# A change to a kernel

A Trainium2 kernel in raw Bass. Each change is traced through the code before it is run; then its result is given, and at the end why.

## The inputs

From the reference program:

~~~python
kernel_name = 'mk_cond_seq_d4_seqx_r8_e497c7'
~~~

The reference program's inputs, by name, type and shape:

~~~text
x: float32 [4, 256, 128]
cond_1024: float32 [4, 128]
mask_BxSxSx11_ik0: int32 [4, 256, 256, 11]
L0_cond_W_mod: float32 [128, 768]
L0_cond_b_mod: float32 [768]
L0_cond_W_qkv: float32 [128, 3072]
L0_cond_W_out: float32 [1024, 128]
L0_cond_b_out: float32 [128]
L0_cond_W1: float32 [128, 512]
L0_cond_b1: float32 [512]
L0_cond_W2: float32 [512, 128]
L0_cond_b2: float32 [128]
L1_cond_W_self: float32 [128, 256]
L1_cond_b_self: float32 [128]
L1_cond_w_bias: float32 [11]
L1_cond_b_bias: float32 []
L1_cond_Wq: float32 [2, 128, 128]
L1_cond_bq: float32 [2, 128]
L1_cond_Wk: float32 [2, 128, 128]
L1_cond_bk: float32 [2, 128]
L1_cond_Wout: float32 [2, 16, 8, 128]
L1_cond_bout: float32 [2, 128]
L2_cond_ln_g: float32 [128]
L2_cond_ln_b: float32 [128]
L2_cond_Wg: float32 [128, 128]
L2_cond_bg: float32 [128]
L2_cond_Wb: float32 [128, 128]
L2_cond_bb: float32 [128]
L2_cond_Wqkv: float32 [384, 128]
L2_cond_bqkv: float32 [384]
L2_cond_Wp: float32 [128, 128]
L2_cond_bp: float32 [128]
L2_cond_W1: float32 [512, 128]
L2_cond_b1: float32 [512]
L2_cond_W2: float32 [128, 512]
L2_cond_b2: float32 [128]
L3_cond_Wqkv: float32 [128, 384]
L3_cond_Wproj: float32 [128, 128]
L3_cond_bproj: float32 [128]
L3_cond_W1: float32 [128, 512]
L3_cond_b1: float32 [512]
L3_cond_W2: float32 [512, 128]
L3_cond_b2: float32 [128]
L3_cond_g1: float32 [128]
L3_cond_be1: float32 [128]
L3_cond_g2: float32 [128]
L3_cond_be2: float32 [128]
L3_cond_Wada: float32 [128, 768]
L3_cond_bada: float32 [768]
~~~

## The kernel

This version passes the check below. Parts that the changes do not touch are left out, as marked.

~~~python
import math
from contextlib import ExitStack
import concourse.bass as bass
from concourse import mybir
ALU = mybir.AluOpType
ACT = mybir.ActivationFunctionType
AX_X = mybir.AxisListType.X
F32 = mybir.dt.float32
BF16 = mybir.dt.bfloat16
I32 = mybir.dt.int32
B, T, D = 4, 256, 128
ROOMS = 2
H_ROOMS = 3
NT = T // 128
H = 16
# ... lines 16 to 21 left out
MASKED = -1.0e30
EPS = 1e-5
W0_COLS = dict(mod=6 * D, v=H * DH0, out=8 * D, w1=FF, w2=FF)
W1_COLS = dict(self_v=D, self_q=D, q=2 * D, k=2 * D, out=2 * D)
W2_COLS = dict(gamma=D, beta=D, q=D, k=D, v=D)
W3_COLS = dict(q=D, k=D, v=D, w1=FF, w2=FF, ada=6 * D)
VEC_COLS = dict(mods=14, b_out0=1, b2_0=1, b1_0=4, b_self=1, bq1=2, bk1=2, bout1=2,
                ln_g=1, ln_b=1, bq2=1, bk2=1, bp=1, bproj=1, b2_3=1, b1_3=4, g1=1, be1=1, g2=1, be2=1, cond=4)
def columns(widths):
    at, out = 0, {}
    for name, n in widths.items():
        out[name] = (at, at + n)
        at += n
    return out, at
W0_AT, W0_N = columns(W0_COLS)
W1_AT, W1_N = columns(W1_COLS)
W2_AT, W2_N = columns(W2_COLS)
W3_AT, W3_N = columns(W3_COLS)
VEC_AT, VEC_N = columns(VEC_COLS)
# ... lines 41 to 46 stand in the diff
PV_LAG = ST_LAG + 2
O_LAG = PV_LAG + 1
STEPS = H + O_LAG + 1
PT_RING = 3
EXP_LN_SET = "natural_log_exp_and_others"
GELU_SET = "gelu_and_others"
PARTS = 3
SLOTS = PARTS * PARTS
HEADS_PER_O = {0: 2, 2: 4, 3: 4}
EXP_SCALE = {0: float(DH0) ** -0.5, 2: 1.0, 3: float(DH) ** -0.5}
L1_UNITS = 2 * NT
L1_LAG = 5
ATTENTIONS = [(layer, b) for layer in (0, 2, 3) for b in range(B)]
HEAVY = [phase for layer, b in ATTENTIONS for phase in ([("gv", b)] if layer == 0 else []) + [("attention", layer, b)]]
def before(layer, b):
    return [("norm", "0a", b)] if layer == 0 else [("norm", f"{layer}a", b), ("qkv", layer, b)]
def after(layer, b):
    return {0: [("norm", "0b", b), ("mlp", 0, b), ("layer1", b)], 2: [("norm", "2b", b)],
            3: [("norm", "3b", b), ("mlp", 3, b)]}[layer]
LIGHT = before(0, 0) + before(0, 1) + [("edges", b) for b in range(B)]
# ... lines 67 to 74 stand in the diff
O_BASE = {a: sum(H // HEADS_PER_O[x[0]] for x in ATTENTIONS[:n]) for n, a in enumerate(ATTENTIONS)}
NORMS = [p for p in LIGHT if p[0] == "norm"]
NORMS_TO_H = [p for p in NORMS if p[1] != "2b"]
X_UPDATES = [p for p in LIGHT if p[0] in ("project", "mlp", "layer1") or p[:2] == ("norm", "2b")]
QKVS = [p for p in LIGHT if p[0] == "qkv"]
MLPS = [p for p in LIGHT if p[0] == "mlp"]
def x_before(phase):
    earlier = [p for p in LIGHT[:LIGHT.index(phase)] if p in X_UPDATES and p[-1] == phase[-1]]
    return X_UPDATES.index(earlier[-1]) + 1 if earlier else 0
def x_after(*phase):
    return X_UPDATES.index(phase) + 1
def h_after(name, b):
# ... lines 87 to 98 stand in the diff
    def can_start(phase):
        name, *args = phase
        if name == "gv":
            return ("norm", "0a", *args) in ended
        if name == "attention":
            layer, b = args
            n = ATTENTIONS.index((layer, b))
            if n >= ROOMS and ("project", *ATTENTIONS[n - ROOMS]) not in ended:
                return False
            return ticks.get(("gv", b), 0) >= 2 if layer == 0 else ended.get(("qkv", layer, b), step) + STACK_TICKS <= step
        if name == "project":
            return ("attention", *args) in ended
        if name == "norm" and args[0] == "0a":
            return args[1] < H_ROOMS or ("attention", 0, args[1] - H_ROOMS) in ended
        if name == "qkv":
# ... lines 114 to 119 stand in the diff
                    last is None or last[0] == "gv" or ticks.get(last, 0) > SCORE_TICKS))):
                tick(phase)
            last = phase
        for _ in range(LIGHT_TICKS):
            phase = next((p for p in LIGHT if p not in ended), None)
            if phase and (phase in ticks or can_start(phase)):
# ... lines 126 to 138 stand in the diff
def s_plan():
    plan = []
    def gv(b):
        for n in range(H // 2):
# ... lines 143 to 157 stand in the diff
S_PLAN = s_plan()
S_BANK_OF = {key: n % 2 for n, key in enumerate(S_PLAN)}
def o_at(layer, i):
    v, n = i - O_LAG, HEADS_PER_O[layer]
    return v // n if 0 <= v < H and v % n == n - 1 else None
def work_plan():
# ... lines 164 to 170 stand in the diff
    def project(layer, b):
        plan.append(("proj", layer, b))
# ... lines 173 to 180 stand in the diff
        plan.append(("nz", b))
        yield
        yield
        plan.append(("sf", b))
        yield
        yield
        plan.extend([("q1", b), ("k1", b)])
        yield
        plan.append(("v1", b))
        yield
        yield
        for i in range(L1_UNITS + L1_LAG):
            if 0 <= i - 5 < L1_UNITS:
                plan.append(("y1", i - 5, b))
            if i < L1_UNITS:
                plan.append(("s1", i, b))
            if 0 <= i - 4 < L1_UNITS:
                plan.append(("wT", i - 4, b))
            yield
    def qkv(layer, b):
        plan.extend([("qk", layer, b), ("v", layer, b)])
        yield
    walk(dict(norm=norm, project=project, mlp=mlp, layer1=layer1, qkv=qkv))
    return {key: n for n, key in enumerate(plan)}
WORK = work_plan()
def cond_seq_kernel(nc, x_t, adj, w0, wqk0, w1, w2, w3, wp2, wproj3, vecs, rows, out_t):
    with ExitStack() as ctx:
# ... lines 208 to 274 left out
        room4 = sb("room4", [128, L1_UNITS * H * NG])
        aff = room4[:, :].rearrange("p (i h m) -> p i h m", i=L1_UNITS, h=H)
# ... lines 277 to 283 left out
        amax = sb("amax", [128, L1_UNITS, H])
        asum = sb("asum", [128, L1_UNITS, H])
        arec = sb("arec", [128, L1_UNITS, H])
# ... lines 287 to 302 left out
        def col(at, name, i=0, n=1):
            return vec[:, VEC_AT[name][0] + i:VEC_AT[name][0] + i + n]
        with nc.Block() as block:
            @block.sync
            def _(sp):
# ... lines 308 to 322 left out
            def _(pool):
# ... lines 324 to 364 left out
            def _(act):
# ... lines 366 to 371 left out
            def _(dve):
# ... lines 373 to 412 left out
            def _(pe):
# ... lines 414 to 458 left out
        stack_zero = sem("stack_zero")
# ... lines 460 to 468 left out
        pairsum_ready = sem("pairsum_ready")
# ... lines 470 to 474 left out
        cond_step = sem("cond_step")
# ... lines 476 to 482 left out
        aff_biased = sem("aff_biased")
        amax_ready = sem("amax_ready")
        aff_shifted = sem("aff_shifted")
# ... lines 486 to 488 left out
        wgt_ready = sem("wgt_ready")
# ... lines 490 to 500 left out
        def wait_free(pe, key):
            if WORK[key] >= 2:
                signal, value = read_by[in_order[WORK[key] - 2]]
                pe.wait_ge(signal, value)
        def s_bank(*key):
            return psum[:, S_BANK + S_BANK_OF[key], :]
        def wait_s_bank_free(pe, *key):
            at = S_PLAN.index(key)
            if at >= 2:
                kind, n, *b = S_PLAN[at - 2]
                reader, of_batch = {"s": (max_done, 0), "mT": (mT_ready, 0), "G": (g_ready, H // 2),
                                    "V by act": (v_by_act, NT), "V by dve": (v_by_dve, NT)}[kind]
# ... lines 513 to 515 left out
        with nc.Block() as block:
            @block.sync
            def _(sp):
# ... lines 519 to 529 left out
                for a, (_, layer, b) in enumerate(QKVS):
                    r = b % ROOMS
                    if a >= ROOMS:
                        sp.wait_ge(stack_ready, 16 * 2 * SLOTS * (a - ROOMS + 1))
                    for p in range(PARTS):
                        sp.wait_ge((part1_ready, part2_ready, part3_ready)[p], (2, 1, 1)[p] * (a + 1))
                        sp.dma_start(scratch[r, p].rearrange("s f t -> f s t"), parts[:, r, p]
                                     ).then_inc(part_in_dram[p], 16)
                    sp.wait_ge(st_full, U_BASE[ATTENTIONS[B + a - ROOMS]] + H)
                    if a < ROOMS:
                        sp.wait_ge(stack_zero, 4 * (a + 1))
                    for p in range(PARTS):
                        sp.wait_ge(part_in_dram[p], 16 * (a + 1))
                        for s in range(2):
                            by_head = scratch[r, p, s].rearrange("(h d) t -> d h t", d=DH)
                            for o in range(PARTS):
                                n = PARTS * p + o if s == 0 else PARTS * o + p
                                sp.dma_start(stacks[DH * n:DH * n + DH, r, s], by_head).then_inc(stack_ready, 16)
                for b in range(B):
                    sp.wait_ge(x_ready, x_after("mlp", 3, b))
                    sp.dma_start(out_t[b], xT[:, b, :]).then_inc(out_stored, 16)
                sp.wait_ge(out_stored, 16 * B)
            @block.gpsimd
            def _(pool):
                sums, zeros, weights = [0], [0], [0]
                def attention(layer, b):
                    q0 = 128 if layer == 3 else 0
                    for i in range(STEPS):
                        yield
                        if 0 <= i - ST_LAG < H:
                            u = U_BASE[layer, b] + i - ST_LAG
                            pool.wait_ge(pt_ready, u + 1)
                            if u >= 2:
                                pool.wait_ge(pt_used, u - 1)
                            nc.gpsimd.tensor_tensor(pairsum[:, u % 2, q0:T], pt[:, u % PT_RING, q0:T],
                                                    pt[:, u % PT_RING, T:2 * T - q0], ALU.add
                                                    ).then_inc(pairsum_ready, 1)
                            sums[0] = u + 1
                        n = i - H - ST_LAG
                        if layer == 0 and b >= B - ROOMS and n >= 0:
                            pool.wait_ge(pairsum_ready, sums[0])
                            if weights[0]:
                                pool.wait_ge(wgt_ready, weights[0])
                            if n == 0:
                                pool.wait_ge(st_full, U_BASE[layer, b] + H)
                            nc.gpsimd.memset(big[64:128, b % ROOMS, n * H * T // 4:(n + 1) * H * T // 4], 0.0
                                             ).then_inc(stack_zero, 1)
                            zeros[0] += 1
                            pool.wait_ge(stack_zero, zeros[0])
                        yield
                def layer1(b):
                    first = L1_UNITS * b
                    for _ in range(7):
                        yield
                    for i in range(L1_UNITS + 4):
                        if i < L1_UNITS:
                            pool.wait_ge(aff_masked, first + i + 1)
                            if i == 0:
                                pool.wait_ge(cond_step, 7 * (b + 1))
                            t, d = i // 2, i % 2
                            bias = bias1[:, b, d, t * NG:(t + 1) * NG].unsqueeze(1).broadcast_to([128, H, NG])
                            nc.gpsimd.tensor_tensor(aff[:, i], aff[:, i], bias, ALU.add).then_inc(aff_biased, 1)
                        w = i - 1
                        if 0 <= w < L1_UNITS:
                            pool.wait_ge(amax_ready, first + w + 1)
                            pool.wait_ge(aff_biased, first + w + 1)
                            nc.gpsimd.tensor_tensor(aff[:, w], aff[:, w],
                                                    amax[:, w, :].unsqueeze(2).broadcast_to([128, H, NG]),
                                                    ALU.subtract).then_inc(aff_shifted, 1)
                        w = i - 3
                        if 0 <= w < L1_UNITS:
                            pool.wait_ge(arec_ready, first + w + 1)
                            if w >= 2:
                                wait_full(pool, ("wT", w - 2, b))
                            nc.gpsimd.tensor_tensor(wgt[:, w % 2, :, 0:NG], aff[:, w],
                                                    arec[:, w, :].unsqueeze(2).broadcast_to([128, H, NG]),
# ... lines 606 to 612 stand in the diff
                    n = NORMS.index(("norm", name, b))
                    yield
                    yield
                    act.wait_ge(mv_ready, NT * (n + 1))
                    nc.scalar.activation(lnv[:], mv[:, :, 1], ACT.Ln, bias=eps[:, 0:1]
                                         ).then_inc(lnv_ready, 1)
                    act.wait_ge(lnv_ready, n + 1)
                    nc.scalar.activation(rstd[:], lnv[:], ACT.Exp, scale=-0.5).then_inc(rstd_ready, 1)
                def gv(b):
                    act.wait_ge(h_ready, h_after("0a", b))
                    nc.scalar.copy(hTb[:, b % H_ROOMS], hT0[:, b % H_ROOMS]).then_inc(hb_ready, 1)
                    for n in range(H // 2):
                        yield
                        act.wait_ge(g_ready, H // 2 * b + n + 1)
                        nc.scalar.copy(gTb[:, b % ROOMS, 2 * n:2 * n + 2], gT[:, b % ROOMS, 2 * n:2 * n + 2]
                                       ).then_inc(gb_ready, 1)
                    for t in range(NT):
                        if b >= ROOMS:
                            act.wait_ge(pt_used, U_BASE[0, b - ROOMS] + H)
# ... lines 632 to 647 stand in the diff
                            if u >= PT_RING:
                                act.wait_ge(pt_used, u - PT_RING + 1)
                            nc.scalar.activation(pt[:, u % PT_RING, 0:width], psum[:, ST_BANK + u % 2, 0:width],
                                                 ACT.Exp, scale=EXP_SCALE[layer]).then_inc(pt_ready, 1)
                        o = o_at(layer, i)
                        if o is not None:
                            o += O_BASE[layer, b]
                            act.wait_ge(pt_used, U_BASE[layer, b] + i - O_LAG + 1)
                            if o >= 2:
                                act.wait_ge(o_done, o - 1)
                            nc.scalar.activation(rden[:, o % 2, :], psum[:, O_BANK + o % 2, T:2 * T],
                                                 ACT.Ln).then_inc(lnsum_ready, 1)
                            act.wait_ge(lnsum_ready, o + 1)
                            nc.scalar.activation(rden[:, o % 2, :], rden[:, o % 2, :], ACT.Exp, scale=-1.0,
                                                 bias=(lnd if layer == 2 else zero)[:, 0:1]).then_inc(rden_ready, 1)
                        yield
                def mlp(layer, b):
                    yield
                    nc.scalar.preload_act_table_set(GELU_SET)
                    for c in range(FC):
                        key = ("ff", layer, c // 2, b)
                        wait_full(act, key)
                        done = FC * MLPS.index(("mlp", layer, b)) + c + 1
# ... lines 671 to 675 left out
                def layer1(b):
                    first = L1_UNITS * b
                    for _ in range(3):
# ... lines 679 to 693 left out
                    for i in range(L1_UNITS + 4):
                        w = i - 2
                        if 0 <= w < L1_UNITS:
                            act.wait_ge(aff_shifted, first + w + 1)
                            nc.scalar.activation(aff[:, w], aff[:, w], ACT.Exp).then_inc(aff_exp, 1)
                        w = i - 4
                        if 0 <= w < L1_UNITS:
# ... lines 701 to 703 left out
                                wait_full(act, ("y1", w - 2, b))
                            nc.scalar.copy(wT[:, w % 2, :], bank(key)).then_inc(wT_ready, 1)
                            read_by[key] = (wT_ready, first + w + 1)
                        yield
                def qkv(layer, b):
                    a = QKVS.index(("qkv", layer, b))
                    yield
                    act.wait_ge(s_full, U_BASE[ATTENTIONS[B + a - ROOMS]] + H)
                    if a >= ROOMS:
                        for p in range(PARTS):
                            act.wait_ge(part_in_dram[p], 16 * (a - ROOMS + 1))
                    key = ("qk", layer, b)
                    wait_full(act, key)
                    for s, name in enumerate("qk"):
                        nc.scalar.activation(parts[:, b % ROOMS, 0, s], bank(key)[:, s * T:(s + 1) * T], ACT.Identity,
                                             bias=col(0, f"b{name}2") if layer == 2 else zero[:, 0:1]
                                             ).then_inc(part1_ready, 1)
                    yield
                    yield
# ... lines 723 to 729 stand in the diff
                xb_at = [0] * B
                def residual(b, x_updates, gb):
                    if x_updates:
                        dve.wait_ge(x_ready, x_updates)
                    else:
                        dve.wait_ge(x_loaded[b], 16)
                    xbs[0] += 1
                    xb_at[b] = xbs[0]
                    nc.vector.tensor_scalar(xb[:, b], xT[:, b], mod(gb, b), None, ALU.add).then_inc(xb_ready, 1)
                def gated(key, b, gate, x_updates):
                    wait_full(dve, key)
                    dve.wait_ge(xb_ready, xb_at[b])
                    nc.vector.scalar_tensor_tensor(out=xT[:, b], in0=bank(key)[:, 0:T], scalar=mod(gate, b),
                                                   in1=xb[:, b], op0=ALU.mult, op1=ALU.add
                                                   ).then_inc(x_ready, 1)
                    read_by[key] = (x_ready, x_updates)
                def norm(name, b):
                    sc = {"0a": SC0A, "0b": SC0B, "2a": SC2, "2b": SC2, "3a": SC3A, "3b": SC3B}[name]
                    gb = {"0a": GB0A, "0b": GB0B, "2a": GB2, "2b": SH2, "3a": GB3A, "3b": GB3B}[name]
                    n = NORMS.index(("norm", name, b))
                    tok, fm = ("tok", name, b), ("fm", name, b)
                    yield
                    wait_full(dve, tok)
                    for t in range(NT):
                        nc.vector.bn_stats(stats[:, t, :], bank(tok)[:, t * 128:(t + 1) * 128]
                                           ).then_inc(stats_ready, 1)
                    for t in range(NT):
                        dve.wait_ge(stats_ready, NT * n + t + 1)
                        nc.vector.bn_aggr(mv[:, t, :], stats[:, t, :]).then_inc(mv_ready, 1)
                    yield
                    yield
                    dve.wait_ge(rstd_ready, n + 1)
                    dve.wait_ge(mv_ready, NT * (n + 1))
                    for t in range(NT):
                        nc.vector.tensor_scalar(xn[:, t, :], bank(tok)[:, t * 128:(t + 1) * 128],
                                                mv[:, t, 0:1], rstd[:, t:t + 1], ALU.subtract, ALU.mult
# ... lines 766 to 773 stand in the diff
                        nc.vector.scalar_tensor_tensor(out=xT[:, b], in0=bank(fm)[:, 0:T], scalar=mod(sc, b),
                                                       in1=xb[:, b], op0=ALU.mult, op1=ALU.add
                                                       ).then_inc(x_ready, 1)
                        read_by[fm] = (x_ready, x_after("norm", "2b", b))
                    else:
                        if name == "0a" and b >= H_ROOMS:
                            dve.wait_ge(st_full, U_BASE[0, b - H_ROOMS] + H)
                        nc.vector.tensor_scalar(hT0[:, b % H_ROOMS] if name == "0a" else hL[:], bank(fm)[:, 0:T],
                                                mod(sc, b), mod(sc + 1, b),
                                                ALU.mult, ALU.add).then_inc(h_ready, 1)
                        read_by[fm] = (h_ready, h_after(name, b))
                    yield
                def gv(b):
                    for n in range(H // 2):
                        if b >= ROOMS and n == 0:
                            dve.wait_ge(st_full, U_BASE[0, b - ROOMS] + H)
                        dve.wait_ge(g_full, H // 2 * b + n + 1)
                        nc.vector.tensor_copy(gT[:, b % ROOMS, 2 * n:2 * n + 2], s_bank("G", n, b).rearrange(
# ... lines 792 to 797 stand in the diff
                        nc.vector.tensor_copy(v0[:, b % ROOMS, t, 512:1024], s_bank("V by dve", t, b)).then_inc(v_by_dve, 1)
                        yield
                def attention(layer, b):
                    for i in range(STEPS):
                        if i < H:
                            u = U_BASE[layer, b] + i
                            at = G_BASE[layer, b] + i // GH
                            g, j = at % 2, i % GH
                            bk = s_bank("s", u)
                            dve.wait_ge(s_full, u + 1)
                            if layer == 3:
                                nc.vector.tensor_reduce(negm[:, g, 0, j:j + 1], bk[:, 0:128], AX_X, ALU.max,
                                                        negate=True)
                                ins = nc.vector.tensor_reduce(negm[:, g, 1, j:j + 1], bk[:, 128:384], AX_X,
                                                              ALU.max, negate=True)
                            else:
                                ins = nc.vector.tensor_reduce(negm[:, g, :, j], bk.rearrange("p (q k) -> p q k", q=NT),
                                                              AX_X, ALU.max, negate=True)
                            ins.then_inc(max_done, 1)
                            if j == GH - 1:
                                dve.wait_ge(max_done, u + 1)
                                if at >= 2:
                                    dve.wait_ge(mT_full, at - 1)
                                hi, lo = m2[:, g, :, 0:GH], m2[:, g, :, GH:2 * GH]
                                nc.vector.tensor_copy(hi, negm[:, g]).then_inc(negm_hi, 1)
                                dve.wait_ge(negm_hi, at + 1)
                                nc.vector.tensor_tensor(lo, negm[:, g], hi, ALU.subtract).then_inc(m2_ready, 1)
                        yield
                        o = o_at(layer, i)
                        if o is not None:
                            c = o
                            o += O_BASE[layer, b]
                            dve.wait_ge(rden_ready, o + 1)
                            nc.vector.tensor_tensor(oT[:, b % ROOMS, c, :], psum[:, O_BANK + o % 2, 0:T],
                                                    rden[:, o % 2, :], ALU.mult).then_inc(o_done, 1)
                        yield
                def project(layer, b):
# ... lines 835 to 841 stand in the diff
                    adj_m = [adj_s[:, b % ROOMS, d].rearrange("p i (m l) -> p (i m) l", l=NL) for d in range(2)]
                    wb = wbias[:, 0:NL].unsqueeze(1).broadcast_to([128, NT * NG, NL])
                    dve.wait_ge(adj_loaded[b], 16 * 2 * NT)
                    for d in range(2):
                        yield
                        nc.vector.tensor_tensor(adj_w[:, d], adj_m[d], wb, ALU.mult).then_inc(adjw_ready, 1)
                    for d in range(2):
                        yield
                        nc.vector.tensor_reduce(cond1[:, d], adj_m[d], AX_X, ALU.add).then_inc(cond_step, 1)
                    for d in range(2):
                        yield
                        dve.wait_ge(adjw_ready, 2 * b + d + 1)
                        nc.vector.tensor_reduce(vb1[:, d], adj_w[:, d], AX_X, ALU.add).then_inc(cond_step, 1)
                    yield
                    dve.wait_ge(cond_step, 7 * b + 4)
                    nc.vector.tensor_scalar(keep1[:, b], cond1[:], 0.0, None, ALU.is_gt).then_inc(cond_step, 1)
                    dve.wait_ge(cond_step, 7 * b + 5)
                    nc.vector.tensor_scalar(cond1[:], keep1[:, b], 1.0, -NEG, ALU.subtract, ALU.mult
                                            ).then_inc(cond_step, 1)
# ... lines 861 to 865 left out
                def layer1(b):
                    first = L1_UNITS * b
# ... lines 868 to 898 left out
                    for i in range(L1_UNITS + L1_LAG):
                        w = i - 5
                        if 0 <= w < L1_UNITS:
# ... lines 902 to 905 left out
                            if w:
                                dve.wait_ge(y1_sum, first + w)
                            nc.vector.tensor_tensor(sfb[:, t * 128:(t + 1) * 128], bank(key)[:, 0:128],
                                                    sfb[:, t * 128:(t + 1) * 128], ALU.add).then_inc(y1_sum, 1)
                            read_by[key] = (y1_sum, first + w + 1)
                        if i < L1_UNITS:
# ... lines 912 to 916 left out
                            read_by["s1", i, b] = (aff_masked, first + i + 1)
                        w = i - 1
                        if 0 <= w < L1_UNITS:
                            dve.wait_ge(aff_biased, first + w + 1)
                            nc.vector.tensor_reduce(amax[:, w, :], aff[:, w], AX_X, ALU.max).then_inc(amax_ready, 1)
                        w = i - 2
                        if 0 <= w < L1_UNITS:
                            dve.wait_ge(aff_exp, first + w + 1)
                            nc.vector.tensor_reduce(asum[:, w, :], aff[:, w], AX_X, ALU.add).then_inc(asum_ready, 1)
                            dve.wait_ge(asum_ready, first + w + 1)
                            nc.vector.reciprocal(arec[:, w, :], asum[:, w, :]).then_inc(arec_ready, 1)
                        yield
                    dve.wait_ge(y1_sum, first + L1_UNITS)
                    nc.vector.scalar_tensor_tensor(out=xT[:, b], in0=sfb[:], scalar=0.0, in1=xT[:, b],
                                                   op0=ALU.max, op1=ALU.add).then_inc(x_ready, 1)
                def qkv(layer, b):
                    a = QKVS.index(("qkv", layer, b))
# ... lines 934 to 940 left out
                                                       in1=parts[:, b % ROOMS, 0, s], op0=ALU.add, op1=ALU.subtract
                                                       ).then_inc(rest_ready, 1)
                    read_by[qk] = (rest_ready, 2 * (a + 1))
                    wait_full(dve, v)
                    vroom = a % H_ROOMS
                    if a >= H_ROOMS:
                        dve.wait_ge(pt_used, U_BASE[ATTENTIONS[B + a - H_ROOMS]] + H)
                    for t in range(NT):
                        src = bank(v)[:, t * D:(t + 1) * D].rearrange("p (h d) -> p h d", h=H)
                        if layer == 2:
                            ins = nc.vector.tensor_tensor(vpad[:, vroom, t, :, 0:DH], src,
                                                          bv2[:, :].rearrange("p (h d) -> p h d", h=H), ALU.add)
                        else:
                            ins = nc.vector.tensor_copy(vpad[:, vroom, t, :, 0:DH], src)
                        ins.then_inc(vpad_ready, 1)
                    read_by[v] = (vpad_ready, NT * (a + 1))
                    yield
                    yield
                    dve.wait_ge(part2_ready, a + 1)
# ... lines 960 to 966 stand in the diff
                    ins.then_inc(work_full[slot(key)], 1)
                def norm(name, b):
                    n = NORMS.index(("norm", name, b))
                    if x_before(("norm", name, b)):
                        pe.wait_ge(x_ready, x_before(("norm", name, b)))
                    else:
                        pe.wait_ge(x_loaded[b], 16)
                    key = ("tok", name, b)
                    wait_free(pe, key)
                    for t in range(NT):
# ... lines 977 to 983 stand in the diff
                    pe.wait_ge(xn_ready, NT * (n + 1))
                    for t in range(NT):
                        ins = nc.tensor.transpose(bank(key)[:, t * 128:(t + 1) * 128], xn[:, t, :], ident[:])
                    done(ins, key)
                    yield
                def gv(b):
                    pe.wait_ge(h_ready, h_after("0a", b))
                    for n in range(H // 2):
                        wait_s_bank_free(pe, "G", n, b)
                        for h in (2 * n, 2 * n + 1):
                            ins = nc.tensor.matmul(s_bank("G", n, b)[:, (h % 2) * T:(h % 2 + 1) * T], a0[:, h, :],
                                                   hT0[:, b % H_ROOMS], start=True, stop=True)
                        ins.then_inc(g_full, 1)
                        yield
                    for t in range(NT):
                        for n, key in enumerate((("V by act", t, b), ("V by dve", t, b))):
                            wait_s_bank_free(pe, *key)
# ... lines 1001 to 1007 stand in the diff
                        a = QKVS.index(("qkv", layer, b))
                        vroom = a % H_ROOMS
                    g_base, u_base, o_base = G_BASE[layer, b], U_BASE[layer, b], O_BASE[layer, b]
                    def scores(h):
                        u = u_base + h
                        bk = s_bank("s", u)
                        wait_s_bank_free(pe, "s", u)
                        keys = hTb[:, b % H_ROOMS] if layer == 0 else stacks[:, b % ROOMS, 1, h]
                        qs = gTb[:, b % ROOMS, h] if layer == 0 else stacks[:, b % ROOMS, 0, h]
                        if layer == 0:
                            pe.wait_ge(hb_ready, b + 1)
                            pe.wait_ge(gb_ready, H // 2 * b + h // 2 + 1)
                        for q in range(NT):
                            lhs = qs[:, q * 128:(q + 1) * 128]
                            if layer != 3:
                                ins = nc.tensor.matmul(bk[:, q * T:(q + 1) * T], lhs, keys, start=True, stop=True)
                            else:
                                at = q * 128
# ... lines 1026 to 1062 left out
                    def values(h):
# ... lines 1064 to 1073 left out
                        if h % hpo == 0 and o >= 2:
                            pe.wait_ge(o_done, o - 1)
                        pe.wait_ge(pt_ready, u + 1)
                        weights = pt[:, u % PT_RING, :]
                        for k in range(NT):
                            lhs = v0[:, b % ROOMS, k, h * DH0:(h + 1) * DH0] if layer == 0 else vpad[:, vroom, k, h, :]
                            q0 = k * 128 if layer == 3 else 0
                            nc.tensor.matmul(bk[at:at + m, q0:T], lhs, weights[:, k * T:(k + 1) * T - q0],
                                             start=(k == 0), stop=(k == NT - 1))
                        q0 = 128 if layer == 3 else 0
                        if q0:
                            nc.tensor.matmul(bk[at:at + m, T:T + q0], ones[:, 0:m], weights[:, 0:q0],
                                             start=True, stop=True)
                        pe.wait_ge(pairsum_ready, u + 1)
                        ins = nc.tensor.matmul(bk[at:at + m, T + q0:2 * T], ones[:, 0:m], pairsum[:, u % 2, q0:T],
                                               start=True, stop=True)
                        ins.then_inc(pt_used, 1)
                    if layer != 0:
                        pe.wait_ge(stack_ready, 16 * 2 * SLOTS * (a + 1))
# ... lines 1093 to 1101 stand in the diff
                            values(i - PV_LAG)
                        yield
                def project(layer, b):
                    chunks = H // HEADS_PER_O[layer]
                    key = ("proj", layer, b)
                    wait_free(pe, key)
                    pe.wait_ge(o_done, O_BASE[layer, b] + chunks)
                    w = (w0s[:, W0_AT["out"][0]:W0_AT["out"][1]].rearrange("p (c n) -> p c n", c=8) if layer == 0
                         else wpad[layer])
                    for c in range(chunks):
                        ins = nc.tensor.matmul(bank(key)[:, 0:T], w[:, c, :], oT[:, b % ROOMS, c, :],
                                               start=(c == 0), stop=(c == chunks - 1))
                    done(ins, key)
                    yield
                def mlp(layer, b):
                    ws, at = (w0s, W0_AT) if layer == 0 else (w3s, W3_AT)
                    pe.wait_ge(h_ready, h_after("0b" if layer == 0 else "3b", b))
                    for n in range(2):
                        key = ("ff", layer, n, b)
                        wait_free(pe, key)
                        for c in range(2):
                            w = at["w1"][0] + (2 * n + c) * 128
# ... lines 1124 to 1131 stand in the diff
                        pe.wait_ge(ff_ready, FC * MLPS.index(("mlp", layer, b)) + c + 1)
                        ins = nc.tensor.matmul(bank(key)[:, 0:T], ws[:, at["w2"][0] + c * 128:at["w2"][0] + (c + 1) * 128],
                                               ff[:, c, :], start=(c == 0), stop=(c == FC - 1))
                    done(ins, key)
                    yield
                def layer1(b):
                    first = L1_UNITS * b
                    def w1(name, d=0):
                        at = W1_AT[name][0] + d * D
                        return w1s[:, at:at + D]
                    pe.wait_ge(x_ready, x_after("mlp", 0, b))
                    wait_free(pe, ("nz", b))
                    done(nc.tensor.matmul(bank(("nz", b))[0:1, 0:T], ones[:, 0:1], xT[:, b], start=True, stop=True),
                         ("nz", b))
                    yield
                    yield
                    key = ("sf", b)
                    wait_free(pe, key)
                    nc.tensor.matmul(bank(key)[:, 0:T], w1("self_v"), xT[:, b], start=True, stop=False)
# ... lines 1151 to 1177 left out
                    for i in range(L1_UNITS + L1_LAG):
                        w = i - 5
                        if 0 <= w < L1_UNITS:
                            key, d = ("y1", w, b), w % 2
                            wait_free(pe, key)
                            pe.wait_ge(wT_ready, first + w + 1)
# ... lines 1184 to 1190 left out
                        if i < L1_UNITS:
# ... lines 1192 to 1200 left out
                        if 0 <= w < L1_UNITS:
                            key = ("wT", w, b)
                            wait_free(pe, key)
                            pe.wait_ge(wgt_ready, first + w + 1)
# ... lines 1205 to 1210 left out
                def qkv(layer, b):
# ... lines 1212 to 1226 left out
                walk(dict(norm=norm, gv=gv, attention=attention, project=project, mlp=mlp, layer1=layer1, qkv=qkv))
def kernel(**inputs):
# ... lines 1229 to 1231 left out
    a = {k: np.asarray(v) for k, v in inputs.items()}
# ... lines 1233 to 1267 left out
    args = {}
    for name, v in arrays.items():
        arrays[name] = v = np.ascontiguousarray(v)
        args[name] = nc.dram_tensor(name, v.shape, mybir.dt.from_np(v.dtype), kind="ExternalInput").ap()
    out_t = nc.dram_tensor("out_t", (B, D, T), F32, kind="ExternalOutput").ap()
    cond_seq_kernel(nc, out_t=out_t, **args)
    r = run_bass_kernel_spmd(nc, [arrays], core_ids=[0])
    return np.ascontiguousarray(r.results[0]["out_t"].transpose(0, 2, 1))
~~~

## The check

Each version is built for the chip and then run in the instruction-level simulator with its race detector on. The run must end, and the outputs must be finite and agree with the reference within bounds. A version can fail by a data race, a semaphore race, a deadlock, NaN or inf, wrong values, a read of memory that it has not written, or a refusal by the build. The simulator fills memory that was never written with NaN and refuses most reads of bytes that still belong to an earlier tile. The race detector takes semaphore waits and drains, with what follows from them, as order. Queue order serves between TensorE's matmuls and transposes, except in the row-tile case below; on another engine it does not order a compute instruction's write after an earlier compute instruction's read, whatever the distance. It also counts as data races, when nothing orders them, two engines on one PSUM bank and 32-partition quadrant, reads included; two matmuls from different row tiles of one tiling mode into one bank and quadrant; and two Pool instructions in which different Q7 cores both read or both write the same 16 partitions, the cores being counted from each operand's start partition. A wait on an engine's compute instruction covers its earlier compute instructions. Most reads of SBUF or PSUM bytes last written under another tensor's name are refused, padding included.

## Change 1, to the kernel above

~~~diff
--- before.py
+++ after.py
@@ -41,6 +41,7 @@
 (SC0A, SH0A, G0A, GB0A, SC0B, SH0B, G0B, GB0B, SC2, SH2, G2, GB2,
  SC3A, SH3A, G3A, GB3A, SC3B, SH3B, G3B, GB3B) = range(20)
 MODS = 20
+POOLF = ACTF = DVEF = True
 GH = 4
 GROUPS = H // GH
 ST_LAG = GH + 2
@@ -67,8 +68,10 @@
 for _n, _a in enumerate(ATTENTIONS):
     LIGHT += before(*ATTENTIONS[_n + ROOMS]) if _n + ROOMS < len(ATTENTIONS) else []
     LIGHT += [("project", *_a)] + after(*_a)
-TICKS = dict(norm=6, edges=8, gv=H // 2 + NT + 1, attention=2 * STEPS, project=2, mlp=4, layer1=7 + L1_UNITS + L1_LAG + 1, qkv=5)
-STACK_TICKS = 22
+FM_TICK = 6
+Y_TICK = 2
+TICKS = dict(norm=FM_TICK + 2, edges=8, gv=H // 2 + 2 * NT + 1, attention=2 * STEPS, project=2, mlp=Y_TICK + 2, layer1=7 + L1_UNITS + L1_LAG + 1, qkv=5)
+STACK_TICKS = 18
 LIGHT_TICKS = 1
 U_BASE = {a: H * n for n, a in enumerate(ATTENTIONS)}
 G_BASE = {a: GROUPS * n for n, a in enumerate(ATTENTIONS)}
@@ -87,12 +90,12 @@
     return NORMS_TO_H.index(("norm", name, b)) + 1
 def mT_step_of(group):
     return GH * (group + 1) + 1
-SCORE_TICKS = 2 * mT_step_of(GROUPS - 1)
+SCORE_TICKS = 2 * H - 1
 def schedule():
     order, ticks, ended = [], {}, {}
     step = 0
     def tick(phase):
-        order.append(phase)
+        order[-1][phase in LIGHT].append(phase)
         ticks[phase] = ticks.get(phase, 0) + 1
         if ticks[phase] == TICKS[phase[0]]:
             ended[phase] = step
@@ -114,6 +117,7 @@
             return ticks.get(("attention", *ATTENTIONS[ATTENTIONS.index(tuple(args)) - ROOMS]), 0) > SCORE_TICKS
         return True
     while len(ended) < len(HEAVY) + len(LIGHT):
+        order.append(([], []))
         last = None
         for phase in HEAVY:
             if phase not in ended and (phase in ticks or (can_start(phase) and (
@@ -126,13 +130,14 @@
                 tick(phase)
         step += 1
     return order
-def walk(phases):
+def walk(phases, light_first=False):
     going = {}
-    for phase in SCHEDULE:
-        if phase not in going:
-            name, *args = phase
-            going[phase] = phases[name](*args) if name in phases else iter(())
-        next(going[phase], None)
+    for heavy, light in SCHEDULE:
+        for phase in light + heavy if light_first else heavy + light:
+            if phase not in going:
+                name, *args = phase
+                going[phase] = phases[name](*args) if name in phases else iter(())
+            next(going[phase], None)
 def mT_step(i):
     return next((g for g in range(GROUPS) if mT_step_of(g) == i), None)
 SCHEDULE = schedule()
@@ -143,15 +148,16 @@
             plan.append(("G", n, b))
             yield
         for t in range(NT):
-            plan.extend([("V by act", t, b), ("V by dve", t, b)])
-            yield
+            for name in ("V by act", "V by dve"):
+                plan.append((name, t, b))
+                yield
     def attention(*a):
         for i in range(STEPS):
             if i < H:
                 plan.append(("s", U_BASE[a] + i))
+            yield
             if mT_step(i) is not None:
                 plan.append(("mT", G_BASE[a] + mT_step(i)))
-            yield
             yield
     walk(dict(gv=gv, attention=attention))
     return plan
@@ -164,7 +170,7 @@
     plan = []
     def norm(name, b):
         plan.append(("tok", name, b))
-        for _ in range(4):
+        for _ in range(FM_TICK):
             yield
         plan.append(("fm", name, b))
         yield
@@ -173,8 +179,8 @@
         yield
     def mlp(layer, b):
         plan.extend(("ff", layer, c, b) for c in range(2))
-        yield
-        yield
+        for _ in range(Y_TICK):
+            yield
         plan.append(("y", layer, b))
         yield
     def layer1(b):
@@ -606,7 +612,7 @@
                                                     ALU.mult).then_inc(wgt_ready, 1)
                             weights[0] = first + w + 1
                         yield
-                walk(dict(attention=attention, layer1=layer1))
+                walk(dict(attention=attention, layer1=layer1), light_first=POOLF)
             @block.scalar
             def _(act):
                 def norm(name, b):
@@ -632,16 +638,17 @@
                         act.wait_ge(v_full, 2 * (NT * b + t) + 1)
                         nc.scalar.copy(v0[:, b % ROOMS, t, 0:512], s_bank("V by act", t, b)).then_inc(v_by_act, 1)
                         yield
+                        yield
                 def attention(layer, b):
                     width = NT * T if layer != 3 else T + 128
                     for i in range(STEPS):
+                        yield
                         g = mT_step(i)
                         if g is not None:
                             at = G_BASE[layer, b] + g
                             act.wait_ge(mT_full, at + 1)
                             nc.scalar.copy(mT[:, at % 2, :], s_bank("mT", at)[:, 0:T // 2].bitcast(BF16)
                                            ).then_inc(mT_ready, 1)
-                        yield
                         if 0 <= i - ST_LAG < H:
                             u = U_BASE[layer, b] + i - ST_LAG
                             act.wait_ge(st_full, u + 1)
@@ -723,7 +730,7 @@
                     act.wait_ge(rest_ready, 2 * (a + 1))
                     nc.scalar.copy(parts[:, b % ROOMS, 1], rest[:, b % ROOMS]).then_inc(part2_ready, 1)
                 nc.scalar.preload_act_table_set(EXP_LN_SET)
-                walk(dict(norm=norm, gv=gv, attention=attention, mlp=mlp, layer1=layer1, qkv=qkv))
+                walk(dict(norm=norm, gv=gv, attention=attention, mlp=mlp, layer1=layer1, qkv=qkv), light_first=ACTF)
             @block.vector
             def _(dve):
                 xbs = [0]
@@ -766,8 +773,8 @@
                                                 ).then_inc(xn_ready, 1)
                     read_by[tok] = (xn_ready, NT * (n + 1))
                     residual(b, x_before(("norm", name, b)), gb)
-                    yield
-                    yield
+                    for _ in range(FM_TICK - 2):
+                        yield
                     wait_full(dve, fm)
                     if name == "2b":
                         dve.wait_ge(xb_ready, xb_at[b])
@@ -792,6 +799,7 @@
                             "p (h t) -> p h t", h=2)).then_inc(g_ready, 1)
                         yield
                     for t in range(NT):
+                        yield
                         if b >= ROOMS:
                             dve.wait_ge(pt_used, U_BASE[0, b - ROOMS] + H)
                         dve.wait_ge(v_full, 2 * (NT * b + t) + 2)
@@ -835,7 +843,7 @@
                     yield
                     gated(("proj", layer, b), b, {0: G0A, 2: G2, 3: G3A}[layer], x_after("project", layer, b))
                 def mlp(layer, b):
-                    for _ in range(3):
+                    for _ in range(Y_TICK + 1):
                         yield
                     gated(("y", layer, b), b, {0: G0B, 3: G3B}[layer], x_after("mlp", layer, b))
                 def edges(b):
@@ -960,7 +968,7 @@
                     nc.vector.tensor_tensor(parts[:, b % ROOMS, 2], rest[:, b % ROOMS], parts[:, b % ROOMS, 1], ALU.subtract
                                             ).then_inc(part3_ready, 1)
                 walk(dict(norm=norm, gv=gv, attention=attention, project=project, mlp=mlp, edges=edges,
-                          layer1=layer1, qkv=qkv))
+                          layer1=layer1, qkv=qkv), light_first=DVEF)
             @block.tensor
             def _(pe):
                 def done(ins, key):
@@ -977,7 +985,7 @@
                         ins = nc.tensor.transpose(bank(key)[:, t * 128:(t + 1) * 128], xT[:, b, t * 128:(t + 1) * 128],
                                                   ident[:])
                     done(ins, key)
-                    for _ in range(4):
+                    for _ in range(FM_TICK):
                         yield
                     key = ("fm", name, b)
                     wait_free(pe, key)
@@ -1001,7 +1009,7 @@
                             at = W0_AT["v"][0] + 512 * n
                             nc.tensor.matmul(s_bank(*key), hT0[:, b % H_ROOMS, t * 128:(t + 1) * 128],
                                              w0s[:, at:at + 512], start=True, stop=True).then_inc(v_full, 1)
-                        yield
+                            yield
                 def attention(layer, b):
                     hpo = HEADS_PER_O[layer]
                     if layer != 0:
@@ -1093,9 +1101,9 @@
                     for i in range(STEPS):
                         if i < H:
                             scores(i)
+                        yield
                         if mT_step(i) is not None:
                             shift_rows(mT_step(i))
-                        yield
                         if 0 <= i - ST_LAG < H:
                             scores_t(i - ST_LAG)
                         if 0 <= i - PV_LAG < H:
@@ -1124,8 +1132,8 @@
                             ins = nc.tensor.matmul(bank(key)[:, c * T:(c + 1) * T], ws[:, w:w + 128], hL[:],
                                                    start=True, stop=True)
                         done(ins, key)
-                    yield
-                    yield
+                    for _ in range(Y_TICK):
+                        yield
                     key = ("y", layer, b)
                     wait_free(pe, key)
                     for c in range(FC):
~~~

### Trace

1. The diff, hunk by hunk.
- `POOLF = ACTF = DVEF = True`: new flags.
- `TICKS`: norm 6 to 8, gv 11 to 13, mlp stays 4; `STACK_TICKS` 22 to 18.
- `SCORE_TICKS` becomes 31; `tick` files a phase under heavy or light of the current step.
- `order.append(([], []))` per step; `walk` gains `light_first`.
- `s_plan`: one V key per tick; "mT" moves to the second half of an attention step. Touches `S_BANK_OF`.
- `work_plan`: "fm" after 6 yields; "y" after 2 as before. Touches `WORK`.
- Pool, ACT and DVE walk light first; PE and both plans stay heavy first.
- ACT gv gets a second yield; the ACT mT copy moves after the yield.
- DVE norm yields 4 before "fm"; DVE gv yields before the V copy; DVE mlp unchanged at 3.
- PE norm yields 6; PE gv yields per V key; `shift_rows` moves after the yield.

2. Constants. `ST_LAG` = 6, `PV_LAG` = 8, `O_LAG` = 9, `STEPS` = 26, attention 52 ticks. Old `SCORE_TICKS` = 2·(4·4+1) = 34. Tick k of an attention (from 1) is step i = (k−1)//2. `scores(15)` is tick 31. `mT_step_of(3)` = 17, so the last `shift_rows` was tick 35 and is now tick 36. `order[-1][phase in LIGHT]` indexes the tuple with 0 or 1, which is valid.

3. Do all generators finish within their ticks? PE norm: "tok" tick 1, "fm" tick 7. DVE norm: stats tick 2, `xn` tick 4, then 4 yields, "fm" read tick 8 = `TICKS` norm. Before the change it was tick 6 of 6. PE gv: G on ticks 1–8, V on 9, 10, 11, 12. ACT gv: V copies on ticks 9 and 11. DVE gv: ticks 10 and 12, all under 13. DVE mlp: tick 4 of 4. Nothing is cut off.

4. Does PE's order still match `S_PLAN`? Both walk heavy first, both put V keys on ticks 9–12 and mT on even ticks. `wait_s_bank_free` waits on the reader of the entry two back, which has the same bank. `v_full` counts 2(NT·b+t)+1 for ACT and +2 for DVE still follow the PE order, because gv phases run one after another. `WORK` "fm" on tick 7 matches PE. Banks stay consistent.

5. Overlap of two attentions. A heavy phase starts when `ticks.get(last, 0) > SCORE_TICKS`, read after `last` has ticked in the same step. So the next attention B has its tick 1 in the step of A's tick 32 at the earliest. Before, it was A's tick 35. B tick k pairs with A tick k+31:
- B1 / A32: PE A second half of i=15; B `scores(0)`.
- B3 / A34, B5 / A36 (A `shift_rows(3)`), B7 / A38 (B `scores(3)`).
A precedes B in `HEAVY`, so in each step A's part is issued first.

6. Can the group buffers `negm`, `m2` (slot `at % 2`) collide? A's group 3 has `at` = G_A+3, written on DVE at A31. B's group 0 has `at` = G_A+4, the slot of A's group 2. B writes `negm[:, g, :, 0]` at B1. The last readers of that slot are `tensor_copy(hi, negm[:, g])` and the `lo` subtract at A23 (i=11). The DVE order of groups is the same as before the change, and `dve.wait_ge(s_full, u + 1)` stands behind PE work that followed `shift_rows(2)` at A28. `m2` is written at B7 under `dve.wait_ge(mT_full, at - 1)` = G_A+3, raised by A's `shift_rows(2)` at A28. `m2_ready` counts stay monotone: A31, then B7. mT order: A36 then B12. Closed by that wait.

7. `pt_ready`, `st_full`, `pt_used` order. A's last `scores_t` is i=21, tick 44; B's first is i=6, B14 = A45. A's last `values` is i=23, tick 48; B's first is B18 = A49. A's last o is i=24, tick 50; B's first is i≥10, B22 or later = A53. Ring check: B's u = U_A+16 exp on ACT at B14 waits `pt_used` ≥ U_A+14, which is A's `values(13)` at i=21, A44, already issued. Pool at B14 waits `pt_used` ≥ u−1 = U_A+15, A's `values(14)` at A46, one step later on PE. That needs `pairsum_ready` U_A+15, from Pool at A42, issued earlier. No cycle; B15's sum waits `values(15)` at A48, whose pairsum came at A44. The ST bank wait in `scores_t` is left out.

8. S-bank waits in the overlap. Plan order: s(A15) at A31, s(B0) at A32, s(B1) A34, then mT(A3), s(B2) at A36, s(B3) A38. s(B3) waits `mT_ready` from the ACT copy at A36, which waits `mT_full` from PE at A36. s(B2) waits on s(B1) max... the entry two back is s(B1), done by DVE at B3. Every reader sits at the same step as its writer, earlier than the waiter.

9. The qkv gate: `ticks > SCORE_TICKS` of the attention ROOMS back. qkv can start in the step of A32. ACT waits `s_full` U+H, raised at A31. SP waits `st_full` U+H, raised at A44, before overwriting `stacks`. Does any engine wait on those stacks before A44? The attention that needs `stack_ready` starts at least 18 steps after qkv ends, A36+18 = A54. The `stack_zero` memsets come at n = i−22 ≥ 0, ticks 46–52, also earlier than A54. `parts` reuse waits `part_in_dram`, posted before SP's `st_full` wait. No cycle here.

10. Light first on ACT, DVE, Pool: can a light part wait on PE work of the same step that stands behind a heavy PE wait on those engines' same-step heavy part? PE heavy parts wait on earlier steps: `shift_rows` at tick 12 needs `m2` of tick 7; `values(h)` needs exp and pairsum two steps i earlier; `scores` in layer 0 needs `gb_ready` for n = h//2, from ACT gv tick n+2. The attention may start in the step of gv tick 2, so `scores(0)` needs ACT's heavy part of that same step. ACT and DVE light parts then run first. In DVE layer1, step i reads "s1" i, and ACT reads "wT" at w = i−4; whether these are offset by a tick from PE depends on yields that are left out. PE runs 12 loop-plus-lead ticks under layer1 = 17 ticks, with `work_plan` at 7 lead yields. The printed norm, project, mlp and qkv parts all read PE output at least one tick late. The schedule cannot be shown to put a layer-0 start on a same-step read.

11. Light waiting on same-step heavy of its own engine. `project` starts in the step the attention ends, tick 52, an empty step; DVE reads it on tick 2. Norm "0a" `hT0` write waits `st_full` of an ended attention. ACT mlp loads `GELU_SET` on tick 2; the printed part has no yield before the omitted lines 671–675, so where the Exp set returns is not printed.

12. Pool: `weights[0]` is set in emission order, so the memset waits on whatever `wgt_ready` value was emitted before it, under either order, and `pool.wait_ge(stack_zero, zeros[0])` orders later `wgt` writes.

13. Weighing. No traced count breaks and no cycle follows from printed lines. The riskiest new access is B's `m2` write during A's tail, closed by `dve.wait_ge(mT_full, at - 1)`. The open risk is a deadlock from light-first order in step 10, possible and not shown. The forecast is a pass.

Verdict before the run: it passes the check (chance of passing: 62 in 100).

### Result

The version failed with a data race.

~~~text
RaceCondition: Serialization hazard (Pool instruction with Q7 core 4 writing SBUF partitions 64-79 then Pool instruction with Q7 core 0 writing SBUF partitions 64-79): the earlier instruction is Pool instruction #95 and engine Pool is only synchronized with Pool instructions through #94 when the current instruction issues; two Q7 cores both reading, or both writing, the same 16 SBUF partitions at the same time can corrupt data and hang the Pool engine (seen on trn2 hardware). Make the Pool engine wait for the earlier instruction's completion before it issues the current one.
Earlier instruction:
I-693 :  PL TensorTensor wait:S[cond_step]>=14 out=[dt.float32@room4_set:[[1280, 128], [1, 320]]] in=[dt.float32@room4_set:[[1280, 128], [1, 320]], dt.float32@bias1_set+80:[[320, 128], [0, 16], [1, 20]]] op=AluOpType.add  update:S[aff_biased]++1
Current instruction:
I-696 :  PL Memset wait:S[wgt_ready]>=4 out=[dt.float32@big_set+525312:[[8192, 64], [1, 1024]]] mode=Const constant=0  update:S[stack_zero]++1
~~~

## Trying a fix

The earlier Pool instruction, #95, is the bias add of `layer1`: `cond_step` 14 is 7·(b+1), so batch 1, i = 0. The current one is the `big[64:128]` memset. It starts at partition 64, so core 0 writes 64-79, which core 4 writes in the add. Its wait, `wgt_ready` 4, counts only batch 0's four weights; the `pairsum_ready` wait does not reach #95 either. Likely trigger: `light_first=POOLF` issues the light add before the heavy memset of the same step. Step 12 checked only `weights[0]`. The memset must wait for the newest `layer1` Pool instruction. The subtract has the same gap. Recording signal and count after all three operations covers both, keeps the new order, and needs no wait inside `layer1`.

~~~diff
--- before.py
+++ after.py
@@ -576,5 +576,5 @@
                             pool.wait_ge(pairsum_ready, sums[0])
                             if weights[0]:
-                                pool.wait_ge(wgt_ready, weights[0])
+                                pool.wait_ge(*weights[0])
                             if n == 0:
                                 pool.wait_ge(st_full, U_BASE[layer, b] + H)
@@ -596,4 +596,5 @@
                             bias = bias1[:, b, d, t * NG:(t + 1) * NG].unsqueeze(1).broadcast_to([128, H, NG])
                             nc.gpsimd.tensor_tensor(aff[:, i], aff[:, i], bias, ALU.add).then_inc(aff_biased, 1)
+                            weights[0] = (aff_biased, first + i + 1)
                         w = i - 1
                         if 0 <= w < L1_UNITS:
@@ -603,4 +604,5 @@
                                                     amax[:, w, :].unsqueeze(2).broadcast_to([128, H, NG]),
                                                     ALU.subtract).then_inc(aff_shifted, 1)
+                            weights[0] = (aff_shifted, first + w + 1)
                         w = i - 3
                         if 0 <= w < L1_UNITS:
@@ -611,5 +613,5 @@
                                                     arec[:, w, :].unsqueeze(2).broadcast_to([128, H, NG]),
                                                     ALU.mult).then_inc(wgt_ready, 1)
-                            weights[0] = first + w + 1
+                            weights[0] = (wgt_ready, first + w + 1)
                         yield
                 walk(dict(attention=attention, layer1=layer1), light_first=POOLF)
~~~

The failing memset now waits for `aff_biased` 5, raised by #95, and that wait covers earlier Pool instructions. After a subtract or a weight product the recorded signal is theirs. Each wait names an instruction already issued on Pool, so it closes no cycle, and later increments are issued after the wait. In the other direction the `stack_zero` wait still orders the memset before `layer1`. A fault elsewhere in the new schedule could have been hidden; that is the remaining risk. Chance of passing: 80 in 100.

The patched version passed the check.

The run confirms that the recorded signal orders the reported pair; the patched version was not run on a chip. This cures the fault and keeps the change whole, giving up overlap of a memset with an add or a subtract. No run tested the subtract's record alone. "Step 12 checked only `weights[0]`" is false: it also quotes `pool.wait_ge(stack_zero, zeros[0])`. Dropping `light_first` would not suffice: in the new schedule the n = 2 memset would still follow trip 1's subtract.

## Why change 1 failed

The check forbids two unordered Pool instructions in which different Q7 cores both read or both write the same 16 partitions, with cores counted from each operand's start partition; by the message this can corrupt data and hang the Pool engine, as seen on trn2.

In the original kernel the schedule protected these lines, as a walk of the printed `schedule()` with the old `TICKS` shows: the last Pool instruction before a memset was a sum, a waited memset or a `wgt` multiply. The retimed schedule puts the start of `layer1(1)` among the memsets.

The trace in hindsight. Step 12 closed the memset with "the memset waits on whatever `wgt_ready` value was emitted before it, under either order". It assumed that a wait on the last `wgt` multiply covers all Pool work of `layer1` issued before the memset; it covers only what was issued up to that multiply. It did not list the memset's neighbours on the Pool queue, and it did not apply the check's Q7 rule to an operand that starts at partition 64.

In the printed Pool `layer1`, the multiply runs only for `w = i - 3` ≥ 0, so trips 0 to 2 leave an add or a subtract last. Walking `schedule()` with the new `TICKS` would have placed trip 0 of batch 1 at tick 48 of attention (0, 2), the tick of its n = 1 memset.

Step 10's "12 loop-plus-lead ticks" is wrong: the plan's 7 lead yields plus 9 trips make 16. Step 7's "B15's sum" is a slip: Pool's sums fall on even ticks, so that sum runs at B16, and the rest of the sentence holds. Step 11's "an empty step" is wrong for attentions (0, 2) and (0, 3), whose memset with n = 3 runs on Pool at tick 52, as step 9's own tick range says. Its "`project` starts in the step the attention ends" gives only the earliest step: `project` of (0, 1) starts seven steps after its attention ends, behind norm "0a" of batch 3. The deadlock feared in step 10 did not appear, and the patched version keeps `light_first`.

To carry over. When a change retimes or reorders phases that share the Pool queue, list every Pool instruction that can now be issued before one whose operand starts at another partition, such as `big[64:128]`. Among these, find the last one, of whichever kind, in which a different Q7 core reads 16 partitions that the later one reads, or writes 16 partitions that the later one writes. Check that the waits cover it: a wait on it, on a Pool compute instruction after it if it is itself a compute instruction, or on another engine's work that waited for it serves.
